# A change to a kernel

A Trainium2 kernel in raw Bass. Each change is traced through the code before it is run; then its result is given, and at the end why.

## The inputs

From the reference program:

~~~python
kernel_name = 'mk_conv_seq_d4_conv_nchw16_r4_045031'
~~~

The reference program's inputs, by name, type and shape:

~~~text
x: float32 [16, 16, 32, 32]
L0_conv_pn_g: float32 [1024]
L0_conv_pn_b: float32 [1024]
L0_conv_Wqk_p: float32 [1024, 2048]
L0_conv_Wv_p: float32 [1024, 1024]
L0_conv_conv_p_w: float32 [128, 1, 3, 3]
L0_conv_conv_p_b: float32 [128]
L0_conv_Wout_p: float32 [1024, 1024]
L0_conv_pln_g: float32 [1024]
L0_conv_pln_b: float32 [1024]
L0_conv_Wqk_w: float32 [1024, 2048]
L0_conv_wn_g: float32 [16384]
L0_conv_wn_b: float32 [16384]
L0_conv_Wv_w: float32 [16384, 1024]
L0_conv_conv_w_w: float32 [128, 1, 3, 3]
L0_conv_conv_w_b: float32 [128]
L0_conv_Wout_w: float32 [1024, 16384]
L1_conv_w1: float32 [16, 16, 3, 3]
L1_conv_b1: float32 [16]
L1_conv_w2: float32 [16, 16, 3, 3]
L1_conv_b2: float32 [16]
L2_conv_w1: float32 [16, 16, 3, 3]
L2_conv_b1: float32 [16]
L2_conv_w2: float32 [16, 16, 3, 3]
L2_conv_b2: float32 [16]
L3_conv_alpha_param: float32 []
L3_conv_beta_param: float32 []
~~~

## The kernel

This version passes the check below. Parts that the changes do not touch are left out, as marked.

~~~python
from contextlib import ExitStack
import concourse.bass as bass
from concourse import mybir
F32 = mybir.dt.float32
FR = mybir.dt.float32r
ALU = mybir.AluOpType
ACT = mybir.ActivationFunctionType
AX = mybir.AxisListType
P = 128
B, C, S = 16, 16, 32
HEADS = 8
PS = 8
PPW = S // PS
TOK = B * PPW * PPW
PD = PS * PS * C
WD = S * S * C
DH = PD // HEADS
KC = PD // P
TT = TOK // P
NBLK = TT * HEADS
BL = B // TT
G = 4
RG = S // G
WP = S + 2
ROWF = WP * B
ROW = S * B
NSLOT = 4
SLOTF = KC * 1024
PREFIX = ["q", "V0", "V1", "k", "V2", "V3", "V4", "v", "V5", "V6", "V7", "wq", "wk", "o"]
NV = WD // P // KC
NO = WD // 1024
V_FIRST = 8
STEPS = 10
NCH = 4
CC = C // NCH
HALF = ROW // 2
SLOTS = STEPS * NCH
LOOP_FROM = NCH + 3
LOOPS = (SLOTS + 1 - LOOP_FROM) // NCH
LOOP_END = LOOP_FROM + NCH * LOOPS
LN_EPS, D_EPS, DT = 1e-5, 1e-6, 0.01
LN2 = 0.6931471805599453
NCONV = 4
WB = 8
WAVES = S // WB
NPIECE = 4
QUAD = 32
def columns(w, layer):
    return (0 if w == 0 else WB * w - 1 - layer), (S if w == WAVES - 1 else WB * (w + 1) - 1 - layer)
def convs_after(s):
    if s == NO - 1:
        return [(WAVES - 1, layer) for layer in range(NCONV)]
    return [(w, s - G + 1 - G * w) for w in range(WAVES - 1) if 0 <= s - G + 1 - G * w < NCONV]
def halo_rows(eng, copy, shifts, w, layer, source, waits, halo_sem):
    a_, b_ = columns(w, layer)
    src, halo = source
    at = slice(a_ * B, b_ * B)
    cols = lambda part, g0, g1, dw: src[part, g0:g1, a_ + dw:b_ + dw, :].rearrange("p g w b -> p g (w b)")
    for semaphore, count in waits:
        eng.wait_ge(semaphore, count)
    for dw in shifts:
        copy(halo[dw * QUAD:(dw + 1) * QUAD, 1:G, at], cols(slice(P - QUAD, P), 0, G - 1, dw)).then_inc(halo_sem, 1)
    for n, dw in enumerate(shifts):
        eng.wait_ge(halo_sem, (w * NCONV + layer) * 2 * len(shifts) + n + 1)
        copy(halo[dw * QUAD:dw * QUAD + C, 0:G - 1, at], cols(slice(0, C), 1, G, dw)).then_inc(halo_sem, 1)
def pairs_done(w, layer, h):
    return (w * NCONV // 2 + layer // 2) * 2 + h + 1
PARAMS = [("pn_g", KC), ("pn_b", KC), ("pln_g", KC), ("pln_b", KC), ("wn_g", P), ("wn_b", P),
          ("cp_w", 9), ("cp_b", 1), ("cw_w", KC), ("cw_b", KC), ("conv_b", NCONV), ("alpha", 1), ("beta", 1),
          ("ident", P), ("mask", P), ("pool", P)]
COL, _at = {}, 0
for _n, _w in PARAMS:
    COL[_n] = (_at, _at + _w)
    _at += _w
NPARAM = _at
UX = ((1, "SV"), (-1, "-SV"))
UY = ((0, "2DV"), (1, "DV"), (-1, "DV"))
UXY = ((2, "DS"), (1, "2DS"), (-1, "-2DS"), (-2, "-DS"))
UYY = ((0, "6DD"), (1, "4DD"), (-1, "4DD"), (2, "DD"), (-2, "DD"))
UXX = ((0, "-2SS"), (2, "SS"), (-2, "SS"))
MATS = ["SV", "-SV", "DV", "2DV", "SS", "-2SS", "DS", "2DS", "-2DS", "-DS", "DD", "4DD", "6DD"]
NF = (S - 2) * B
EDGE_BANK = (3, 4, 0, 1)
NVM = 2 * len(MATS) * P
def build(nc, x_patch, x_window, x_conv, params, wqk_p, wv_p, wout_p, wqk_w, wv_w, wout_w,
          conv_band, conv_halo, vmats, edge, out):
    with ExitStack() as ctx:
        def sb(name, cols):
            return ctx.enter_context(nc.sbuf_tensor(name, [P, cols], F32))
        def sem(name):
            return ctx.enter_context(nc.semaphore(name))
        with ExitStack() as shared:
            vmr = shared.enter_context(nc.sbuf_tensor("vmr", [P, NVM], FR))
            u_parts = shared.enter_context(nc.sbuf_tensor("u_parts", [P, 2 * NCH * ROWF], FR))
        ring = sb("ring", NSLOT * SLOTF)
        prm = sb("prm", NPARAM)
# ... lines 97 to 100 left out
        reg_b = sb("reg_b", 2048)
# ... lines 102 to 107 left out
        bank = ctx.enter_context(nc.psum_tensor("bank", [P, 8, 512], F32))
        def par(name):
            a, b = COL[name]
            return prm[:, a:b]
# ... lines 112 to 128 left out
        at = [0]
        def sm(cols):
            at[0] += cols
            return small[:, at[0] - cols:at[0]]
        rstd_p, patch_part, patch_part2 = (reg_c[:, n * TOK:(n + 1) * TOK] for n in range(1, 4))
        wsum, wsq_sum, wrstd, pl_sum, pl_sq_sum, pl_rstd = (sm(B) for _ in range(6))
        pl = sm(KC * B)
        pl_sq = reg_f[:, 0:KC * B]
        pln = sm(KC * 2 * B)
        negmax, psum_exp, pinv = sm(NBLK), sm(NBLK), sm(NBLK)
        logit, lmax, wexp, wwt, omd, fct, line, ds, nds = (sm(2) for _ in range(9))
        eps_ln = sm(1)
        dst = sm(TOK // 4)
        wft = sm(KC * 2 * B)
        ld_patch, ld_prm, ld_win, ld_img = sem("ld_patch"), sem("ld_prm"), sem("ld_win"), sem("ld_img")
        ld_slot = [sem(f"ld_slot{r}") for r in range(NSLOT)]
        ld_band, ld_vm = sem("ld_band"), sem("ld_vm")
        pe = {n: sem("pe_" + n) for n in (
            "slot_used", "patch_mean", "patch_var", "win_mean", "pool", "win_var", "pl_mean", "pl_var", "qkv",
            "scores", "vt", "pt", "attn", "out", "ds", "conv", "fld1", "fld2", "edge", "chunk")}
        ve = {n: sem("ve_" + n) for n in (
            "order", "consts", "patch_part", "patch_centred", "fl", "win_sums", "win_centred", "win_sq_sums", "xw", "pl_sums",
            "pl_sq_sums", "pln", "negmax", "prob", "pf", "dsl", "stage", "conv", "bank_turn", "img",
            "clip1", "clip2", "num", "slope", "outer", "cross", "kh", "cliph", "diff", "clipd", "u", "pad", "fin", "halo", "u_in")}
        ac = {n: sem("ac_" + n) for n in (
            "order", "patch_sq", "patch_std", "fl", "win_sq", "win_std", "pl_std", "qkv", "vt", "exp", "pt", "rows",
            "wwk", "wv", "conv", "p2", "sqr", "lnw", "psq", "w15", "lnd", "inv", "beta", "x3", "hi", "halo", "u_in")}
        po = {n: sem("po_" + n) for n in ("zero", "stat", "bandz", "pick", "vm", "padz", "lo", "cxy", "m", "absum", "hn")}
        ld_last, st_out = [sem(f"ld_last{n}") for n in range(NPIECE)], sem("st_out")
        block = ctx.enter_context(nc.Block())
        stat = reg_e
        STATF = KC * B + B
        stat_v = [reg_e[:, 1024 + m * STATF:1024 + (m + 1) * STATF] for m in range(4)]
        CB = (RG + 2) * C
        bands = reg_c[:, 0:3 * NCONV * CB].rearrange("p (m n) -> p m n", n=CB)
        hmats = xw[:, 0:2 * NCONV * P].rearrange("p (m n) -> p m n", n=P)
        halo_of = {0: reg_e[:, :].rearrange("p (g n) -> p g n", g=G), 1: reg_f[:, :].rearrange("p (g n) -> p g n", g=G)}
        def halo_source(layer):
            return (xa4, halo_of[0]) if layer % 2 == 0 else (xb4, halo_of[1])
        def halo_waits(w, layer):
            if layer == 0:
                return [(ve["stage"], G * (w + 1)), (po["zero"], 4)]
            before = ve if layer % 2 == 0 else ac
            return [(before["conv"], pairs_done(w, layer - 1, 1))]
        la = [NVM + 2 * NCH * ROWF]
        def arena(cols):
            la[0] += cols
            return ring[:, la[0] - cols:la[0]]
        u = [reg_a[:, x * ROWF:(x + 1) * ROWF] for x in range(3)] + [reg_g[:, 0:ROWF]]
        u3 = lambda c: u[c].rearrange("p (w b) -> p w b", b=B)
        x3 = arena(NCH * ROW).rearrange("p (x n) -> p x n", x=NCH)
        edge_m = arena(P)
        dual = lambda cols: [arena(cols) for _ in range(2)]
        u_hi = [u_parts[:, c * ROWF:(c + 1) * ROWF] for c in range(NCH)]
        u_lo = [u_parts[:, (NCH + c) * ROWF:(NCH + c + 1) * ROWF] for c in range(NCH)]
        u_in = lambda c: u[c][:, B:(S + 1) * B]
        u_half = lambda c, half: u[c][:, B + half * HALF:B + (half + 1) * HALF]
        vm = ring[:, la[0]:la[0] + NVM]
        fld = dual(5 * NF)
        p2, cxy, mxy, slope = dual(NF), dual(NF), dual(NF), dual(NF)
        ab, abs_ = dual(2 * NF), dual(NF)
        num = dual(2 * NF)
        lnw, den = dual(NF), dual(2 * NF)
        kh = dual(2 * NF)
        hb, dif = ([reg_b[:, n * NF:(n + 1) * NF] for n in ns] for ns in ((0, 1), (2, 3)))
        assert la[0] <= NSLOT * SLOTF
        def bank_set(q):
            return 5 - 5 * q
        def fields_in(q, n, m=1):
            return bank[:, bank_set(q) + n:bank_set(q) + n + m, 0:NF]
        def mat(name, first):
            n = MATS.index(name) + (0 if first else len(MATS))
            return vmr[:, n * P:(n + 1) * P]
        def slot_ready(eng, k):
            eng.wait_ge(ld_slot[k % NSLOT], 16 * (k // NSLOT + 1))
        k0 = len(PREFIX)
        k1 = k0 + NV - V_FIRST
        U_PREFIX = V_FIRST + 2
        U_V = U_PREFIX + NV - V_FIRST
        U_ALL = U_V + NO
# ... lines 209 to 218 left out
        def _(sp):
            sp.dma_start(reg_a[:, :], x_patch).then_inc(ld_patch, 16)
            sp.dma_start(xw[:, 0:P * B], x_window).then_inc(ld_win, 16)
            vslot = 0
            for k, kind in enumerate(PREFIX + ["V"] * NSLOT):
                if k >= NSLOT:
                    sp.wait_ge(*released[k - NSLOT])
                if kind in ("q", "k"):
                    n0 = 0 if kind == "q" else PD
                    src = wqk_p.rearrange("(p k) n -> p k n", k=KC)[:, :, n0:n0 + PD]
                elif kind == "v":
                    src = wv_p.rearrange("(p k) n -> p k n", k=KC)
                elif kind == "o":
                    src = wout_p.rearrange("(h d) n -> d h n", d=DH)
                elif kind in ("wq", "wk"):
                    src = wqk_w[("wq", "wk").index(kind)].rearrange("p (k n) -> p k n", k=KC)
                else:
                    src = wv_w[vslot].rearrange("p (k n) -> p k n", k=KC)
                    vslot += 1
                sp.dma_start(slot[k % NSLOT], src).then_inc(ld_slot[k % NSLOT], 16)
            with sp.Fori(1, (NV - V_FIRST) // NSLOT) as i:
                for m in range(NSLOT):
                    sp.wait_ge(pe["slot_used"], i * NSLOT + (U_PREFIX + m - NSLOT + 1))
                    r = (k0 + m) % NSLOT
                    sp.dma_start(ring[:, r * SLOTF:(r + 1) * SLOTF], wv_w[i * NSLOT + (V_FIRST + m)]).then_inc(ld_slot[r], 16)
            with sp.Fori(0, NO // NSLOT - 1) as i:
                for m in range(NSLOT):
                    sp.wait_ge(pe["slot_used"], i * NSLOT + (U_V + m - NSLOT + 1))
                    r = (k1 + m) % NSLOT
                    sp.dma_start(ring[:, r * SLOTF:(r + 1) * SLOTF], wout_w[i * NSLOT + m]).then_inc(ld_slot[r], 16)
            for s_ in range(NO - NSLOT, NO):
                sp.wait_ge(pe["slot_used"], U_V + s_ - NSLOT + 1)
                r = (k1 + s_) % NSLOT
                if s_ < NO - 1:
                    sp.dma_start(ring[:, r * SLOTF:(r + 1) * SLOTF], wout_w[s_]).then_inc(ld_slot[r], 16)
            for n in range(NPIECE):
                sp.dma_start(ring[:, r * SLOTF + n * SLOTF // NPIECE:r * SLOTF + (n + 1) * SLOTF // NPIECE],
                             wout_w[NO - 1, :, n * SLOTF // NPIECE:(n + 1) * SLOTF // NPIECE]).then_inc(ld_last[n], 16)
            sp.wait_ge(pe["slot_used"], U_ALL)
            sp.dma_start(vm, vmats).then_inc(ld_vm, 16)
            sp.dma_start(edge_m, edge).then_inc(ld_vm, 16)
            for x in range(NCH):
                sp.wait_ge(ve["fin"], x + 1)
                sp.dma_start(out[x * P:(x + 1) * P, :], x3[:, x, :]).then_inc(st_out, 16)
            sp.wait_ge(st_out, 16 * NCH)
        @block.tensor
        def _(te):
            def used(ins):
                ins.then_inc(pe["slot_used"], 1)
            def all_sum(dst, src, ready, value, signal):
                te.wait_ge(ready, value)
                te.matmul(dst, ones[:, :], src, start=True, stop=True).then_inc(pe[signal], 1)
            def project_t(k, first, between=None):
                slot_ready(te, k)
# ... lines 273 to 286 left out
            def thin(k, lhs, b_, n0, start, stop, pieces=False):
                for c in range(KC):
                    if pieces and c % (KC // NPIECE) == 0:
                        te.wait_ge(ld_last[c // (KC // NPIECE)], 16)
                    for j in range(4):
                        ins = te.matmul(bank[32 * j:32 * j + 32, b_, n0:n0 + 256], lhs(c),
                                        slot[k % NSLOT][:, c, 256 * j:256 * j + 256],
                                        start=start and c == 0, stop=stop and c == KC - 1, skip_group_check=True)
                return ins
            def v_slot(s):
                k = PREFIX.index(f"V{s}")
                slot_ready(te, k)
                used(thin(k, lambda c: xw[:, (s * KC + c) * B:(s * KC + c) * B + 2 * B], 7, 0, s == 0, False))
# ... lines 300 to 306 left out
            def window_sums():
                te.wait_ge(ve["patch_centred"], 1)
                all_sum(bank[:, 0, 0:B], wsq_sum, ve["win_sq_sums"], 1, "win_var")
                all_sum(bank[:, 1, 0:B], pl_sum, ve["pl_sums"], 1, "pl_mean")
# ... lines 311 to 386 left out
            def conv(w, layer):
                a_, b_ = columns(w, layer)
                src, halo = halo_source(layer)
                out_ = lambda g: bank[:, g, 0:(b_ - a_) * B]
                for g in range(G):
                    if layer % 2:
                        te.wait_ge(ac["conv"], pairs_done(w, layer - 1, g // 2))
                    elif layer:
                        te.wait_ge(ve["conv"], pairs_done(w, layer - 1, g // 2))
                    elif w:
                        te.wait_ge(ve["conv"], pairs_done(w - 1, NCONV - 1, g // 2))
                    for dw in range(3):
                        te.matmul(out_(g), bands[:, layer * 3 + dw, C:C + P],
                                  src[:, g, a_ + dw:b_ + dw, :], start=(dw == 0), stop=False)
                te.wait_ge(ac["halo"], 2 * (w * NCONV + layer + 1))
                te.wait_ge(ve["halo"], 4 * (w * NCONV + layer + 1))
                for g in range(G):
                    te.matmul(out_(g), hmats[0:6 * C, layer + (NCONV if g == G - 1 else 0), :], halo[0:6 * C, g, a_ * B:b_ * B],
                              start=False, stop=True).then_inc(pe["conv"], 1)
            def chunk_rows(x, g, half):
                w0 = half * S // 2
                return te.matmul(bank[QUAD * g:QUAD * (g + 1), 4 + x, (1 - half) * HALF:(2 - half) * HALF],
                                 pick[:, x * QUAD:(x + 1) * QUAD],
                                 xa4[:, g, 1 + w0:1 + w0 + S // 2, :], start=True, stop=True, skip_group_check=True)
            for s_ in range(NO):
# ... lines 412 to 416 left out
                if s_ == NO - 1:
                    te.wait_ge(po["pick"], 1)
                    te.wait_ge(ve["conv"], pairs_done(WAVES - 2, NCONV - 1, 1))
                    for x in range(NCH):
                        te.wait_ge(ve["bank_turn"], NO + x + 1)
# ... lines 422 to 424 left out
                for w, layer in convs_after(s_):
# ... lines 426 to 429 left out
                    conv(w, layer)
            te.wait_ge(ac["u_in"], NCH)
            for h in range(2):
                te.wait_ge(ve["conv"], pairs_done(WAVES - 1, NCONV - 1, h))
                for x in range(NCH):
                    for g in (2 * h, 2 * h + 1):
                        ins = chunk_rows(x, g, 1)
                    if h:
                        ins.then_inc(pe["chunk"], 1)
            def stencil(dst, part, first, terms, high):
                p3 = part.rearrange("p (w b) -> p w b", b=B)
                for n, (off, m) in enumerate(terms):
                    last = te.matmul(dst[:, 0:NF], mat(m, first), p3[:, 2 + off:S + off, :],
                                     start=(high and n == 0), stop=(not high and n == len(terms) - 1))
                return last
            def fields(k, c, first, reuse):
                b1 = bank_set((c + 1) % 2)
                if first and c == 0:
                    te.wait_ge(ac["u_in"], NCH + 2)
                    te.wait_ge(ve["u_in"], 2)
                te.wait_ge(ac["hi"], k)
                if reuse:
                    te.wait_ge(ve["kh"], k - 2)
                for n, terms in enumerate((UX, UY, UXY)):
                    stencil(bank[:, b1 + n, :], u_hi[c], first, terms, True)
# ... lines 455 to 458 left out
                if reuse or c:
                    te.wait_ge(ve["clip2"], k - 1)
                for n, terms in enumerate((UYY, UXX)):
                    stencil(bank[:, 3 + n, :], u_hi[c], first, terms, True)
# ... lines 463 to 467 left out
                fields(c + 1, c, True, c >= 2)
            with te.Fori(1, STEPS) as i:
                for c in range(NCH):
                    fields(i * NCH + (c + 1), c, False, True)
            for x in range(NCH):
                if x < 2:
                    te.wait_ge(ve["clip2"], SLOTS)
                else:
                    te.wait_ge(ve["kh"], SLOTS - 1)
                te.wait_ge(ve["pad"], SLOTS - NCH + x + 1)
                te.matmul(bank[:, EDGE_BANK[x], :], edge_m, u_in(x), start=True, stop=True).then_inc(pe["edge"], 1)
        @block.vector
        def _(v):
            n_order = [0]
            def then(ins):
                n_order[0] += 1
                ins.then_inc(ve["order"], 1)
                v.wait_ge(ve["order"], n_order[0])
            def kb(row, k):
                return row.unsqueeze(1).to_broadcast([P, k, row.shape[1]])
# ... lines 488 to 498 left out
            then(v.tensor_scalar(mean, bank[:, 0, 0:TOK], 1.0 / PD, None, ALU.mult))
            v.tensor_tensor(fl, fl, kb(mean, KC), ALU.subtract).then_inc(ve["patch_centred"], 1)
            for w2 in range(2):
                ins = v.tensor_reduce(reg_g[:, w2 * 256:(w2 + 1) * 256],
# ... lines 503 to 518 left out
            v.wait_ge(pe["pool"], 1)
            v.tensor_tensor(xwk, xwk, kb(wsum, P), ALU.subtract).then_inc(ve["win_centred"], 1)
            for q in range(4):
                then(v.tensor_copy(pl[32 * q:32 * q + 32, :], bank[32 * q:32 * q + 32, 3, q * P:(q + 1) * P]))
# ... lines 523 to 536 left out
            then(v.tensor_tensor(xwk, xwk, par("wn_g").unsqueeze(2).to_broadcast([P, P, B]), ALU.mult))
            v.tensor_tensor(xwk, xwk, par("wn_b").unsqueeze(2).to_broadcast([P, P, B]), ALU.add).then_inc(ve["xw"], 1)
            v.wait_ge(ac["pl_std"], 1)
            then(v.reciprocal(pl_rstd, pl_rstd))
            then(v.tensor_tensor(pl3, pl3, kb(pl_rstd, KC), ALU.mult))
            then(v.tensor_tensor(pl3, pl3, par("pln_g").unsqueeze(2).to_broadcast([P, KC, B]), ALU.mult))
            v.tensor_tensor(pln.rearrange("p (k b) -> p k b", b=2 * B)[:, :, 0:B], pl3,
                            par("pln_b").unsqueeze(2).to_broadcast([P, KC, B]), ALU.add).then_inc(ve["pln"], 1)
            for n in range(4):
                v.wait_ge(pe["scores"], n + 1)
                if n == 0:
                    v.wait_ge(ac["qkv"], 12)
                then(v.scalar_tensor_tensor(prob[:, 4 * n:4 * n + 4, :],
                                            bank[:, n, :].rearrange("p (i k) -> p i k", k=P), DH ** -0.5,
                                            kb(par("mask"), 4), ALU.mult, ALU.add))
            v.tensor_reduce(negmax, prob, AX.X, ALU.max, negate=True).then_inc(ve["negmax"], 1)
            v.wait_ge(ac["vt"], 4)
            then(v.tensor_scalar(reg_g[:, :], reg_f[:, :], par("cp_w")[:, 4:5], par("cp_b"), ALU.mult, ALU.add))
# ... lines 555 to 588 left out
            v.wait_ge(pe["slot_used"], U_PREFIX)
            v.wait_ge(ac["wwk"], 1)
            qk = reg_b[:, 256:512]
            then(v.tensor_tensor(qk, bank[:, 6, 0:256], reg_b[:, 0:256], ALU.mult))
            then(v.tensor_reduce(logit, qk.rearrange("p (h d) -> p h d", h=2), AX.X, ALU.add))
            then(v.tensor_scalar(logit, logit, DH ** -0.5, None, ALU.mult))
            then(v.tensor_reduce(lmax, logit.unsqueeze(2), AX.X, ALU.max))
            v.tensor_tensor(logit, logit, lmax, ALU.subtract).then_inc(ve["dsl"], 1)
            v.wait_ge(ac["wwk"], 2)
            then(v.tensor_reduce(lmax, wexp.unsqueeze(2), AX.X, ALU.add))
            then(v.reciprocal(lmax, lmax))
# ... lines 600 to 609 left out
            then(v.tensor_scalar(reg_b[:, 0:64], ones[:, 0:64], ds[:, 0:1], None, ALU.mult))
            v.tensor_scalar(reg_b[:, 64:128], ones[:, 0:64], ds[:, 1:2], None, ALU.mult).then_inc(ve["dsl"], 1)
            v.wait_ge(pe["ds"], 1)
            for t in range(TT):
# ... lines 614 to 618 left out
            for t in range(TT):
# ... lines 620 to 623 left out
                v.tensor_tensor(xv, xv, tr.rearrange("p w (g b) -> p w g b", b=BL), ALU.add).then_inc(ve["img"], 1)
            v.wait_ge(ac["wv"], 1)
            wv_s, w0, t1, t2 = (reg_b[:, 256 * n:256 * n + 256] for n in range(4))
            for h in range(2):
# ... lines 628 to 635 left out
            v.tensor_tensor(wft, t1, t2, ALU.add).then_inc(ve["bank_turn"], NSLOT)
            def conv(w, layer):
                a_, b_ = columns(w, layer)
                for h in range(2):
                    v.wait_ge(pe["conv"], (w * NCONV + layer) * G + 2 * h + 2)
                    xv = xa4[:, 2 * h:2 * h + 2, 1 + a_:1 + b_, :]
                    v.scalar_tensor_tensor(
                        xv, bank[:, 2 * h:2 * h + 2, 0:(b_ - a_) * B].rearrange("p g (w b) -> p g w b", b=B),
                        par("conv_b")[:, layer:layer + 1], xv, ALU.add, ALU.add).then_inc(ve["conv"], 1)
            for s_ in range(NO):
                i, m = s_ // NSLOT, s_ % NSLOT
# ... lines 647 to 650 left out
                xv = xa4[:, m, 1 + WB * i:1 + WB * (i + 1), :]
                v.tensor_tensor(xv, xv, tr.rearrange("p (w b) -> p w b", b=2 * B)[:, :, 0:B],
                                ALU.add).then_inc(ve["stage"], 1)
                for w, layer in convs_after(s_):
                    halo_rows(v, v.tensor_copy, (1, 2), w, layer, halo_source(layer), halo_waits(w, layer), ve["halo"])
                    if layer % 2:
                        conv(w, layer)
            def f(par_, n, m=1):
                return fld[par_][:, n * NF:(n + m) * NF]
            def slot_step(k, q, c, new, old, end, first=False):
                n = 1 - q
                if old:
                    v.wait_ge(po["m"], k - 1)
                    v.tensor_tensor(num[n][:, 0:NF], mxy[n], fields_in(n, 2)[:, 0, :], ALU.subtract).then_inc(ve["num"], 1)
                if new:
                    v.wait_ge(pe["fld1"], k)
                    v.tensor_scalar(f(q, 0, 3).rearrange("p (x n) -> p x n", x=3), fields_in(q, 0, 3), 10.0, -10.0,
                                    ALU.min, ALU.max).then_inc(ve["clip1"], 1)
                if old:
                    v.wait_ge(ve["num"], k - 1)
                    v.wait_ge(po["hn"], k - 1)
                    v.wait_ge(ac["inv"], k - 1)
                    v.tensor_tensor(kh[n].rearrange("p (x n) -> p x n", x=2), num[n].rearrange("p (x n) -> p x n", x=2),
                                    fields_in(n, 0, 2), ALU.mult).then_inc(ve["kh"], 1)
                if new:
                    v.wait_ge(pe["fld2"], k)
                    v.tensor_scalar(f(q, 3, 2).rearrange("p (x n) -> p x n", x=2), bank[:, 3:5, 0:NF], 10.0, -10.0,
                                    ALU.min, ALU.max).then_inc(ve["clip2"], 1)
                    v.wait_ge(ac["sqr"], k)
                    v.scalar_tensor_tensor(slope[q], fields_in(q, 1)[:, 0, :], 1.0, p2[q],
                                           ALU.add, ALU.add).then_inc(ve["slope"], 1)
                    v.wait_ge(ve["clip2"], k)
                    v.scalar_tensor_tensor(ab[q].rearrange("p (x n) -> p x n", x=2), fields_in(q, 0, 2), 1.0,
                                           f(q, 3, 2).rearrange("p (x n) -> p x n", x=2),
                                           ALU.add, ALU.mult).then_inc(ve["outer"], 1)
                if end:
                    v.wait_ge(ac["beta"], k - 2)
                    v.scalar_tensor_tensor(dif[q], kh[q][:, 0:NF], par("alpha"), hb[q],
                                           ALU.mult, ALU.add).then_inc(ve["diff"], 1)
                if old:
                    v.wait_ge(ve["kh"], k - 1)
                    v.tensor_scalar(kh[n], kh[n], 5.0, -5.0, ALU.min, ALU.max).then_inc(ve["cliph"], 1)
                if end:
                    v.wait_ge(ve["diff"], k - 2)
                    v.tensor_scalar(dif[q], dif[q], 1.0, -1.0, ALU.min, ALU.max).then_inc(ve["clipd"], 1)
                if new:
                    v.wait_ge(po["cxy"], k)
                    v.scalar_tensor_tensor(cxy[q], cxy[q], -2.0, f(q, 2), ALU.mult, ALU.mult).then_inc(ve["cross"], 1)
                if end:
                    v.wait_ge(ve["clipd"], k - 2)
                    if first:
                        v.wait_ge(ac["x3"], k - 2)
                    inner = u[c][:, 2 * B:S * B]
                    v.scalar_tensor_tensor(inner, dif[q], DT, inner,
                                           ALU.mult, ALU.add).then_inc(ve["u"], 1)
                    v.wait_ge(ve["u"], k - 2)
                    v.tensor_copy(u3(c)[:, 1:S + 1:S - 1, :], u3(c)[:, 2:S:S - 3, :]).then_inc(ve["pad"], 1)
            for n in ("alpha", "beta"):
                then(v.scalar_tensor_tensor(par(n), par(n), -1.0, par(n), ALU.mult, ALU.max))
            for x in range(1, NCH, 2):
                v.wait_ge(pe["chunk"], NCH + x + 1)
                v.tensor_copy(u_half(x, 1), bank[:, 4 + x, 0:HALF]).then_inc(ve["u_in"], 1)
            finished = ((0,), (1,), (2, 3))
            for k in range(1, LOOP_FROM):
                slot_step(k, k % 2, (k - 3) % NCH, True, k > 1, k > 2, True)
            with v.Fori(1, LOOPS + 1) as i:
                for m in range(NCH):
                    slot_step(i * NCH + (m + 3), (m + 3) % 2, m, True, True, True)
            for k in range(LOOP_END, SLOTS + 3):
                slot_step(k, k % 2, (k - 3) % NCH, k <= SLOTS, k <= SLOTS + 1, True, False)
                for x in finished[k - SLOTS] if k >= SLOTS else ():
                    v.wait_ge(pe["edge"], x + 1)
                    v.wait_ge(ac["x3"], x + 1)
                    v.scalar_tensor_tensor(x3[:, x, :], bank[:, EDGE_BANK[x], :], 0.7, x3[:, x, :],
                                           ALU.mult, ALU.add).then_inc(ve["fin"], 1)
        @block.scalar
        def _(a):
            a.dma_start(prm[:, :], params).then_inc(ld_prm, 16)
            nc.scalar.preload_act_table_set("sqrt_and_others")
            a.wait_ge(ve["consts"], 1)
            a.wait_ge(ve["patch_centred"], 1)
            a.activation(reg_b[:, :], reg_a[:, :], ACT.Square).then_inc(ac["patch_sq"], 1)
            a.wait_ge(pe["patch_var"], 1)
            a.activation(rstd_p, bank[:, 1, 0:TOK], ACT.Sqrt, bias=eps_ln, scale=1.0 / PD).then_inc(ac["patch_std"], 1)
            a.wait_ge(ld_prm, 16)
            for c in range(KC):
                a.wait_ge(ve["fl"], c + 1)
                a.activation(fl[:, c, :], fl[:, c, :], ACT.Identity, bias=par("pn_b")[:, c:c + 1]).then_inc(ac["fl"], 1)
            a.wait_ge(ve["win_centred"], 1)
            a.activation(reg_g[:, :], xw[:, 0:P * B], ACT.Square).then_inc(ac["win_sq"], 1)
            for n in range(4):
                if n == 2:
                    a.wait_ge(pe["win_var"], 1)
                    a.activation(wrstd, bank[:, 0, 0:B], ACT.Sqrt, bias=eps_ln, scale=1.0 / WD).then_inc(ac["win_std"], 1)
                a.wait_ge(pe["qkv"], n + 1)
                a.activation(reg_c[:, n * 512:(n + 1) * 512], bank[:, 4 + n % 2, :], ACT.Copy).then_inc(ac["qkv"], 1)
            a.wait_ge(po["zero"], 1)
            a.dma_start(xa4[:, :, 1:S + 1, :], x_conv.rearrange("p (g w b) -> p g w b", g=G, b=B)).then_inc(ld_img, 16)
            for n in range(4):
                a.wait_ge(pe["qkv"], 4 + n + 1)
                a.activation(reg_d[:, n * 512:(n + 1) * 512], bank[:, 4 + n % 2, :], ACT.Copy).then_inc(ac["qkv"], 1)
            a.wait_ge(pe["pl_var"], 1)
            a.activation(pl_rstd, bank[:, 2, 0:B], ACT.Sqrt, bias=eps_ln, scale=1.0 / PD).then_inc(ac["pl_std"], 1)
            for n in range(4):
                a.wait_ge(pe["qkv"], 8 + n + 1)
                a.activation(reg_e[:, n * 512:(n + 1) * 512], bank[:, 4 + n % 2, :], ACT.Copy).then_inc(ac["qkv"], 1)
            for n in range(4):
                a.wait_ge(pe["vt"], n + 1)
                a.activation(reg_f[:, n * 512:(n + 1) * 512], bank[:, 4 + n % 2, :], ACT.Copy).then_inc(ac["vt"], 1)
            a.wait_ge(ve["negmax"], 1)
            for i in range(NBLK):
                a.activation(prob[:, i, :], prob[:, i, :], ACT.Exp, bias=negmax[:, i:i + 1],
                             accum_out=psum_exp[:, i:i + 1]).then_inc(ac["exp"], 1)
            for n in range(4):
                a.wait_ge(pe["pt"], n + 1)
                a.activation(reg_b[:, n * 512:(n + 1) * 512], bank[:, 4 + n % 2, :], ACT.Copy).then_inc(ac["pt"], 1)
            a.wait_ge(pe["slot_used"], U_PREFIX)
            a.activation(reg_b[:, 0:256], bank[:, 6, 256:512], ACT.Copy).then_inc(ac["wwk"], 1)
            a.wait_ge(ve["dsl"], 1)
            a.activation(wexp, logit, ACT.Exp).then_inc(ac["wwk"], 1)
            for n in range(4):
                a.wait_ge(pe["out"], n + 1)
                a.activation(reg_c[:, n * 512:(n + 1) * 512], bank[:, 4 + n % 2, :], ACT.Copy).then_inc(ac["rows"], 1)
            a.wait_ge(pe["slot_used"], U_V)
            a.wait_ge(ve["img"], TT)
            a.activation(reg_b[:, 0:256], bank[:, 7, 0:256], ACT.Copy).then_inc(ac["wv"], 1)
            nc.scalar.preload_act_table_set("natural_log_exp_and_others")
            for w, layer in [c for s_ in range(NO) for c in convs_after(s_)]:
                a_, b_ = columns(w, layer)
                halo_rows(a, lambda o, i: a.activation(o, i, ACT.Copy), (0,), w, layer, halo_source(layer),
                          halo_waits(w, layer), ac["halo"])
                if (w, layer) == (WAVES - 1, 0):
                    a.wait_ge(po["padz"], 2)
                    for x in range(NCH):
                        a.wait_ge(pe["chunk"], x + 1)
                        a.activation(u_half(x, 0), bank[:, 4 + x, HALF:2 * HALF], ACT.Copy).then_inc(ac["u_in"], 1)
                if layer % 2:
                    continue
                for h in range(2):
                    a.wait_ge(pe["conv"], (w * NCONV + layer) * G + 2 * h + 2)
                    a.activation(xb4[:, 2 * h:2 * h + 2, 1 + a_:1 + b_, :],
                                 bank[:, 2 * h:2 * h + 2, 0:(b_ - a_) * B].rearrange("p g (w b) -> p g w b", b=B),
                                 ACT.Relu, bias=par("conv_b")[:, layer:layer + 1]).then_inc(ac["conv"], 1)
            def u_there(c):
                a.wait_ge(ac["u_in"], NCH + c // 2 + 1)
                if c % 2:
                    a.wait_ge(ve["u_in"], c // 2 + 1)
            def high(k, c, later):
                if not later:
                    u_there(c)
                    a.activation(u_hi[c], u[c], ACT.Copy).then_inc(ac["hi"], 1)
                    return
                a.wait_ge(ve["pad"], k - NCH)
                a.wait_ge(pe["fld2"], k - NCH)
                a.activation(u_hi[c][:, B:(S + 1) * B], u_in(c), ACT.Copy).then_inc(ac["hi"], 1)
            def slot_step(k, q, new, end, c, first=False):
                if c is not None:
                    high(k + 1, c, not first or k >= NCH)
                if end:
                    a.wait_ge(ve["cliph"], k - 2)
                    a.activation(hb[q], kh[q][:, NF:2 * NF], ACT.Copy, scale=par("beta")).then_inc(ac["beta"], 1)
                if not new:
                    return
                a.wait_ge(ve["clip1"], k)
                a.activation(p2[q], fld[q][:, 0:NF], ACT.Square).then_inc(ac["p2"], 1)
                a.activation(fields_in(q, 0, 3), fld[q][:, 0:3 * NF].rearrange("p (x n) -> p x n", x=3),
                             ACT.Square).then_inc(ac["sqr"], 1)
                a.wait_ge(ve["slope"], k)
                a.activation(lnw[q], slope[q], ACT.Ln, bias=D_EPS).then_inc(ac["lnw"], 1)
                a.activation(den[q][:, 0:NF], slope[q], ACT.Square).then_inc(ac["psq"], 1)
                a.wait_ge(ac["lnw"], k)
                a.activation(den[q][:, NF:2 * NF], lnw[q], ACT.Exp, bias=LN2, scale=1.5).then_inc(ac["w15"], 1)
                a.wait_ge(ac["psq"], k)
                a.wait_ge(ac["w15"], k)
                a.activation(den[q], den[q], ACT.Ln, bias=D_EPS).then_inc(ac["lnd"], 1)
                a.wait_ge(ve["outer"], k)
                a.wait_ge(ac["lnd"], k)
                a.activation(fields_in(q, 0, 2), den[q].rearrange("p (x n) -> p x n", x=2), ACT.Exp,
                             scale=-1.0).then_inc(ac["inv"], 1)
                if first and k <= NCH:
                    a.activation(x3[:, k - 1, :], u_in(k - 1), ACT.Copy, scale=0.3).then_inc(ac["x3"], 1)
            for x in (0, 2):
                a.wait_ge(pe["chunk"], NCH + x + 1)
                a.activation(u_half(x, 1), bank[:, 4 + x, 0:HALF], ACT.Copy).then_inc(ac["u_in"], 1)
            high(1, 0, False)
            for k in range(1, LOOP_FROM):
                slot_step(k, k % 2, True, k > 2, k % NCH, True)
            with a.Fori(1, LOOPS + 1) as i:
                for m in range(NCH):
                    slot_step(i * NCH + (m + 3), (m + 3) % 2, True, True, (m + 3) % NCH)
            for k in range(LOOP_END, SLOTS + 3):
                slot_step(k, k % 2, k <= SLOTS, True, k % NCH if k < SLOTS else None)
        @block.gpsimd
        def _(p):
            p.memset(xa[:, :], 0.0).then_inc(po["zero"], 1)
            p.wait_ge(pe["scores"], 4)
            p.memset(reg_d[:, :], 0.0).then_inc(po["zero"], 1)
            p.wait_ge(pe["attn"], 4)
            p.wait_ge(ve["xw"], 1)
            for m in range(NSLOT):
                n = V_FIRST + m
                p.tensor_copy(stat_v[m], xw[:, n * KC * B:n * KC * B + STATF]).then_inc(po["stat"], 1)
# ... lines 853 to 877 left out
            p.memset(reg_a[:, :], 0.0).then_inc(po["padz"], 1)
            p.memset(reg_g[:, :], 0.0).then_inc(po["padz"], 1)
            p.wait_ge(ld_vm, 32)
            p.tensor_copy(vmr[:, :], vm).then_inc(po["vm"], 1)
            def low(k, c, later=True):
                p.wait_ge(ac["hi"], k)
                at = slice(B, (S + 1) * B) if later else slice(0, ROWF)
                p.tensor_tensor(u_lo[c][:, at], u[c][:, at], u_hi[c][:, at].bitcast(F32),
                                ALU.subtract).then_inc(po["lo"], 1)
            def slot_step(k, q, c, new, old, padded, later=True):
                n = 1 - q
                if old:
                    if padded:
                        p.wait_ge(ve["pad"], k - 3)
                    p.wait_ge(ve["cross"], k - 1)
                    p.tensor_tensor(abs_[n], ab[n][:, 0:NF], ab[n][:, NF:2 * NF], ALU.add).then_inc(po["absum"], 1)
                    p.wait_ge(po["absum"], k - 1)
                    p.tensor_tensor(num[n][:, NF:2 * NF], abs_[n], cxy[n], ALU.add).then_inc(po["hn"], 1)
                if c is not None:
                    low(k + 1, c, later)
                if new:
                    p.wait_ge(ve["clip1"], k)
                    p.tensor_tensor(cxy[q], fld[q][:, 0:NF], fld[q][:, NF:2 * NF], ALU.mult).then_inc(po["cxy"], 1)
                    p.wait_ge(ve["clip2"], k)
                    p.tensor_tensor(mxy[q], fld[q][:, 3 * NF:4 * NF], fld[q][:, 4 * NF:5 * NF], ALU.mult).then_inc(po["m"], 1)
            low(1, 0, False)
            for k in range(1, LOOP_FROM):
                slot_step(k, k % 2, k % NCH, True, k > 1, k > 3, k >= NCH)
            with p.Fori(1, LOOPS + 1) as i:
                for m in range(NCH):
                    slot_step(i * NCH + (m + 3), (m + 3) % 2, (m + 3) % NCH, True, True, True)
            for k in range(LOOP_END, SLOTS + 2):
                slot_step(k, k % 2, k % NCH if k < SLOTS else None, k <= SLOTS, True, True)
    return nc
def vertical_operators(np):
    sv = np.eye(S) * 2 + np.eye(S, k=1) + np.eye(S, k=-1)
    dv = np.eye(S, k=1) - np.eye(S, k=-1)
    edge = np.eye(S)
    edge[0], edge[S - 1] = edge[1], edge[S - 2]
    ops = {"SV": sv / 8, "DV": dv / 8, "SS": sv @ sv / 64, "DS": dv @ sv / 64, "DD": dv @ dv / 64}
    def op(name):
        factor = name[:-2]
        return {"": 1, "-": -1}.get(factor) or int(factor), ops[name[-2:]]
    four = lambda m: np.kron(m.T, np.eye(CC))
    mats = [four(op(n)[0] * op(n)[1]) for n in MATS] + [four(op(n)[0] * op(n)[1] @ edge) for n in MATS]
    return (np.concatenate(mats, 1).astype(np.float32), four(edge).astype(np.float32))
def kernel(**inputs):
# ... lines 925 to 948 left out
    cols = {
# ... lines 950 to 955 left out
        "conv_b": np.tile(conv_b.T, (RG, 1)),
# ... lines 957 to 966 left out
    for n in ("x_patch", "x_window", "x_conv", "params", "wqk_p", "wv_p", "wout_p", "wqk_w", "wv_w", "wout_w",
# ... lines 968 to 970 left out
        args.append(nc.dram_tensor(n, arrays[n].shape, F32, kind="ExternalInput").ap())
    args.append(nc.dram_tensor("out", (NCH * P, ROW), F32, kind="ExternalOutput").ap())
# ... lines 973 to 977 left out
~~~

## The check

Each version is built for the chip and then run in the instruction-level simulator with its race detector on. The run must end, and the outputs must be finite and agree with the reference within bounds. A version can fail by a data race, a semaphore race, a deadlock, NaN or inf, wrong values, a read of memory that it has not written, or a refusal by the build. The simulator fills memory that was never written with NaN and refuses most reads of bytes that still belong to an earlier tile. The race detector takes semaphore waits and drains, with what follows from them, as order. Queue order serves between TensorE's matmuls and transposes, except in the row-tile case below; on another engine it does not order a compute instruction's write after an earlier compute instruction's read, whatever the distance. It also counts as data races, when nothing orders them, two engines on one PSUM bank and 32-partition quadrant, reads included; two matmuls from different row tiles of one tiling mode into one bank and quadrant; and two Pool instructions in which different Q7 cores both read or both write the same 16 partitions, the cores being counted from each operand's start partition. A wait on an engine's compute instruction covers its earlier compute instructions. Most reads of SBUF or PSUM bytes last written under another tensor's name are refused, padding included.

## Change 1, to the kernel above

~~~diff
--- before.py
+++ after.py
@@ -139,6 +139,7 @@
         logit, lmax, wexp, wwt, omd, fct, line, ds, nds = (sm(2) for _ in range(9))
         eps_ln = sm(1)
         dst = sm(TOK // 4)
+        neg_ab, ten_ab, mid_ab = sm(2), sm(2), sm(1)
         wft = sm(KC * 2 * B)
         ld_patch, ld_prm, ld_win, ld_img = sem("ld_patch"), sem("ld_prm"), sem("ld_win"), sem("ld_img")
         ld_slot = [sem(f"ld_slot{r}") for r in range(NSLOT)]
@@ -149,10 +150,10 @@
         ve = {n: sem("ve_" + n) for n in (
             "order", "consts", "patch_part", "patch_centred", "fl", "win_sums", "win_centred", "win_sq_sums", "xw", "pl_sums",
             "pl_sq_sums", "pln", "negmax", "prob", "pf", "dsl", "stage", "conv", "bank_turn", "img",
-            "clip1", "clip2", "num", "slope", "outer", "cross", "kh", "cliph", "diff", "clipd", "u", "pad", "fin", "halo", "u_in")}
+            "clip1", "clipxy", "clip2", "num", "slope", "outer", "cross", "kh", "diff", "clipd", "u", "scales", "fin", "halo", "u_in")}
         ac = {n: sem("ac_" + n) for n in (
             "order", "patch_sq", "patch_std", "fl", "win_sq", "win_std", "pl_std", "qkv", "vt", "exp", "pt", "rows",
-            "wwk", "wv", "conv", "p2", "sqr", "lnw", "psq", "w15", "lnd", "inv", "beta", "x3", "hi", "halo", "u_in")}
+            "wwk", "wv", "conv", "p2", "sqr", "sqxy", "lnw", "psq", "w15", "lnd", "inv", "low_end", "ends", "x3", "pad", "hi", "halo", "u_in")}
         po = {n: sem("po_" + n) for n in ("zero", "stat", "bandz", "pick", "vm", "padz", "lo", "cxy", "m", "absum", "hn")}
         ld_last, st_out = [sem(f"ld_last{n}") for n in range(NPIECE)], sem("st_out")
         block = ctx.enter_context(nc.Block())
@@ -190,7 +191,8 @@
         num = dual(2 * NF)
         lnw, den = dual(NF), dual(2 * NF)
         kh = dual(2 * NF)
-        hb, dif = ([reg_b[:, n * NF:(n + 1) * NF] for n in ns] for ns in ((0, 1), (2, 3)))
+        up, ends = dual(2 * NF), dual(2 * NF)
+        dif = reg_b[:, 0:NF]
         assert la[0] <= NSLOT * SLOTF
         def bank_set(q):
             return 5 - 5 * q
@@ -474,7 +476,7 @@
                     te.wait_ge(ve["clip2"], SLOTS)
                 else:
                     te.wait_ge(ve["kh"], SLOTS - 1)
-                te.wait_ge(ve["pad"], SLOTS - NCH + x + 1)
+                te.wait_ge(ac["pad"], SLOTS - NCH + x + 1)
                 te.matmul(bank[:, EDGE_BANK[x], :], edge_m, u_in(x), start=True, stop=True).then_inc(pe["edge"], 1)
         @block.vector
         def _(v):
@@ -657,15 +659,14 @@
                         conv(w, layer)
             def f(par_, n, m=1):
                 return fld[par_][:, n * NF:(n + m) * NF]
-            def slot_step(k, q, c, new, old, end, first=False):
+            def slot_step(k, q, c, new, old, first=False):
                 n = 1 - q
-                if old:
-                    v.wait_ge(po["m"], k - 1)
-                    v.tensor_tensor(num[n][:, 0:NF], mxy[n], fields_in(n, 2)[:, 0, :], ALU.subtract).then_inc(ve["num"], 1)
                 if new:
                     v.wait_ge(pe["fld1"], k)
-                    v.tensor_scalar(f(q, 0, 3).rearrange("p (x n) -> p x n", x=3), fields_in(q, 0, 3), 10.0, -10.0,
+                    v.tensor_scalar(f(q, 0, 2).rearrange("p (x n) -> p x n", x=2), fields_in(q, 0, 2), 10.0, -10.0,
                                     ALU.min, ALU.max).then_inc(ve["clip1"], 1)
+                    v.tensor_scalar(fields_in(q, 2)[:, 0, :], fields_in(q, 2)[:, 0, :], 10.0, -10.0,
+                                    ALU.min, ALU.max).then_inc(ve["clipxy"], 1)
                 if old:
                     v.wait_ge(ve["num"], k - 1)
                     v.wait_ge(po["hn"], k - 1)
@@ -683,41 +684,45 @@
                     v.scalar_tensor_tensor(ab[q].rearrange("p (x n) -> p x n", x=2), fields_in(q, 0, 2), 1.0,
                                            f(q, 3, 2).rearrange("p (x n) -> p x n", x=2),
                                            ALU.add, ALU.mult).then_inc(ve["outer"], 1)
-                if end:
-                    v.wait_ge(ac["beta"], k - 2)
-                    v.scalar_tensor_tensor(dif[q], kh[q][:, 0:NF], par("alpha"), hb[q],
-                                           ALU.mult, ALU.add).then_inc(ve["diff"], 1)
+                    v.wait_ge(po["cxy"], k)
+                    v.wait_ge(ve["clipxy"], k)
+                    v.scalar_tensor_tensor(cxy[q], cxy[q], -2.0, fields_in(q, 2)[:, 0, :],
+                                           ALU.mult, ALU.mult).then_inc(ve["cross"], 1)
                 if old:
-                    v.wait_ge(ve["kh"], k - 1)
-                    v.tensor_scalar(kh[n], kh[n], 5.0, -5.0, ALU.min, ALU.max).then_inc(ve["cliph"], 1)
-                if end:
-                    v.wait_ge(ve["diff"], k - 2)
-                    v.tensor_scalar(dif[q], dif[q], 1.0, -1.0, ALU.min, ALU.max).then_inc(ve["clipd"], 1)
+                    v.wait_ge(ac["ends"], k - 1)
+                    v.scalar_tensor_tensor(dif, ends[n][:, 0:NF], mid_ab, ends[n][:, NF:2 * NF],
+                                           ALU.subtract, ALU.add).then_inc(ve["diff"], 1)
+                    v.wait_ge(ve["diff"], k - 1)
+                    v.tensor_scalar(dif, dif, 1.0, -1.0, ALU.min, ALU.max).then_inc(ve["clipd"], 1)
+                    v.wait_ge(ve["clipd"], k - 1)
+                    if first:
+                        v.wait_ge(ac["x3"], k - 1)
+                    inner = u[c][:, 2 * B:S * B]
+                    v.scalar_tensor_tensor(inner, dif, -DT, inner,
+                                           ALU.mult, ALU.add).then_inc(ve["u"], 1)
                 if new:
-                    v.wait_ge(po["cxy"], k)
-                    v.scalar_tensor_tensor(cxy[q], cxy[q], -2.0, f(q, 2), ALU.mult, ALU.mult).then_inc(ve["cross"], 1)
-                if end:
-                    v.wait_ge(ve["clipd"], k - 2)
-                    if first:
-                        v.wait_ge(ac["x3"], k - 2)
-                    inner = u[c][:, 2 * B:S * B]
-                    v.scalar_tensor_tensor(inner, dif[q], DT, inner,
-                                           ALU.mult, ALU.add).then_inc(ve["u"], 1)
-                    v.wait_ge(ve["u"], k - 2)
-                    v.tensor_copy(u3(c)[:, 1:S + 1:S - 1, :], u3(c)[:, 2:S:S - 3, :]).then_inc(ve["pad"], 1)
+                    v.wait_ge(po["m"], k)
+                    v.wait_ge(ac["sqxy"], k)
+                    v.tensor_tensor(num[q][:, 0:NF], mxy[q], fields_in(q, 2)[:, 0, :], ALU.subtract).then_inc(ve["num"], 1)
             for n in ("alpha", "beta"):
                 then(v.scalar_tensor_tensor(par(n), par(n), -1.0, par(n), ALU.mult, ALU.max))
+            both = prm[:, COL["alpha"][0]:COL["beta"][1]]
+            then(v.tensor_scalar(neg_ab, both, -1.0, None, ALU.mult))
+            then(v.tensor_scalar(ten_ab, both, 10.0, None, ALU.mult))
+            then(v.tensor_tensor(mid_ab, par("alpha"), par("beta"), ALU.add))
+            v.tensor_scalar(mid_ab, mid_ab, 5.0, None, ALU.mult).then_inc(ve["scales"], 1)
             for x in range(1, NCH, 2):
                 v.wait_ge(pe["chunk"], NCH + x + 1)
                 v.tensor_copy(u_half(x, 1), bank[:, 4 + x, 0:HALF]).then_inc(ve["u_in"], 1)
-            finished = ((0,), (1,), (2, 3))
+            v.wait_ge(ve["scales"], 1)
+            finished = ((0, 1), (2, 3))
             for k in range(1, LOOP_FROM):
-                slot_step(k, k % 2, (k - 3) % NCH, True, k > 1, k > 2, True)
+                slot_step(k, k % 2, (k - 2) % NCH, True, k > 1, True)
             with v.Fori(1, LOOPS + 1) as i:
                 for m in range(NCH):
-                    slot_step(i * NCH + (m + 3), (m + 3) % 2, m, True, True, True)
-            for k in range(LOOP_END, SLOTS + 3):
-                slot_step(k, k % 2, (k - 3) % NCH, k <= SLOTS, k <= SLOTS + 1, True, False)
+                    slot_step(i * NCH + (m + 3), (m + 3) % 2, (m + 1) % NCH, True, True)
+            for k in range(LOOP_END, SLOTS + 2):
+                slot_step(k, k % 2, (k - 2) % NCH, k <= SLOTS, True)
                 for x in finished[k - SLOTS] if k >= SLOTS else ():
                     v.wait_ge(pe["edge"], x + 1)
                     v.wait_ge(ac["x3"], x + 1)
@@ -795,29 +800,41 @@
                 a.wait_ge(ac["u_in"], NCH + c // 2 + 1)
                 if c % 2:
                     a.wait_ge(ve["u_in"], c // 2 + 1)
+            def pad(k, c):
+                a.wait_ge(ve["u"], k)
+                a.activation(u3(c)[:, 1:S + 1:S - 1, :], u3(c)[:, 2:S:S - 3, :], ACT.Copy).then_inc(ac["pad"], 1)
             def high(k, c, later):
                 if not later:
                     u_there(c)
                     a.activation(u_hi[c], u[c], ACT.Copy).then_inc(ac["hi"], 1)
                     return
-                a.wait_ge(ve["pad"], k - NCH)
+                pad(k - NCH, c)
+                a.wait_ge(ac["pad"], k - NCH)
                 a.wait_ge(pe["fld2"], k - NCH)
                 a.activation(u_hi[c][:, B:(S + 1) * B], u_in(c), ACT.Copy).then_inc(ac["hi"], 1)
-            def slot_step(k, q, new, end, c, first=False):
+            def slot_step(k, q, new, old, c, first=False):
+                n = 1 - q
                 if c is not None:
                     high(k + 1, c, not first or k >= NCH)
-                if end:
-                    a.wait_ge(ve["cliph"], k - 2)
-                    a.activation(hb[q], kh[q][:, NF:2 * NF], ACT.Copy, scale=par("beta")).then_inc(ac["beta"], 1)
+                if new:
+                    a.wait_ge(ve["clip1"], k)
+                    a.activation(p2[q], fld[q][:, 0:NF], ACT.Square).then_inc(ac["p2"], 1)
+                    a.activation(fields_in(q, 0, 2), fld[q][:, 0:2 * NF].rearrange("p (x n) -> p x n", x=2),
+                                 ACT.Square).then_inc(ac["sqr"], 1)
+                if old:
+                    a.wait_ge(ve["kh"], k - 1)
+                    a.activation(up[n], kh[n], ACT.Relu, bias=5.0).then_inc(ac["low_end"], 1)
+                    a.wait_ge(ac["low_end"], k - 1)
+                    a.activation(ends[n][:, 0:NF], up[n][:, 0:NF], ACT.Relu, bias=ten_ab[:, 0:1], scale=neg_ab[:, 0:1])
+                    a.activation(ends[n][:, NF:2 * NF], up[n][:, NF:2 * NF], ACT.Relu, bias=ten_ab[:, 1:2],
+                                 scale=neg_ab[:, 1:2]).then_inc(ac["ends"], 1)
                 if not new:
                     return
-                a.wait_ge(ve["clip1"], k)
-                a.activation(p2[q], fld[q][:, 0:NF], ACT.Square).then_inc(ac["p2"], 1)
-                a.activation(fields_in(q, 0, 3), fld[q][:, 0:3 * NF].rearrange("p (x n) -> p x n", x=3),
-                             ACT.Square).then_inc(ac["sqr"], 1)
                 a.wait_ge(ve["slope"], k)
                 a.activation(lnw[q], slope[q], ACT.Ln, bias=D_EPS).then_inc(ac["lnw"], 1)
                 a.activation(den[q][:, 0:NF], slope[q], ACT.Square).then_inc(ac["psq"], 1)
+                a.wait_ge(ve["cross"], k)
+                a.activation(fields_in(q, 2)[:, 0, :], fields_in(q, 2)[:, 0, :], ACT.Square).then_inc(ac["sqxy"], 1)
                 a.wait_ge(ac["lnw"], k)
                 a.activation(den[q][:, NF:2 * NF], lnw[q], ACT.Exp, bias=LN2, scale=1.5).then_inc(ac["w15"], 1)
                 a.wait_ge(ac["psq"], k)
@@ -833,13 +850,18 @@
                 a.wait_ge(pe["chunk"], NCH + x + 1)
                 a.activation(u_half(x, 1), bank[:, 4 + x, 0:HALF], ACT.Copy).then_inc(ac["u_in"], 1)
             high(1, 0, False)
+            a.wait_ge(ve["scales"], 1)
             for k in range(1, LOOP_FROM):
-                slot_step(k, k % 2, True, k > 2, k % NCH, True)
+                slot_step(k, k % 2, True, k > 1, k % NCH, True)
             with a.Fori(1, LOOPS + 1) as i:
                 for m in range(NCH):
                     slot_step(i * NCH + (m + 3), (m + 3) % 2, True, True, (m + 3) % NCH)
-            for k in range(LOOP_END, SLOTS + 3):
+            for k in range(LOOP_END, SLOTS + 2):
                 slot_step(k, k % 2, k <= SLOTS, True, k % NCH if k < SLOTS else None)
+                if k > SLOTS - 2:
+                    pad(k - 1, (k - 2) % NCH)
+                if k == SLOTS - 2:
+                    pad(SLOTS - 3, 0)
         @block.gpsimd
         def _(p):
             p.memset(xa[:, :], 0.0).then_inc(po["zero"], 1)
@@ -884,11 +906,11 @@
                 at = slice(B, (S + 1) * B) if later else slice(0, ROWF)
                 p.tensor_tensor(u_lo[c][:, at], u[c][:, at], u_hi[c][:, at].bitcast(F32),
                                 ALU.subtract).then_inc(po["lo"], 1)
-            def slot_step(k, q, c, new, old, padded, later=True):
+            def slot_step(k, q, c, new, old, after, later=True):
                 n = 1 - q
                 if old:
-                    if padded:
-                        p.wait_ge(ve["pad"], k - 3)
+                    if after:
+                        p.wait_ge(ve["u"], k - 2)
                     p.wait_ge(ve["cross"], k - 1)
                     p.tensor_tensor(abs_[n], ab[n][:, 0:NF], ab[n][:, NF:2 * NF], ALU.add).then_inc(po["absum"], 1)
                     p.wait_ge(po["absum"], k - 1)
@@ -902,7 +924,7 @@
                     p.tensor_tensor(mxy[q], fld[q][:, 3 * NF:4 * NF], fld[q][:, 4 * NF:5 * NF], ALU.mult).then_inc(po["m"], 1)
             low(1, 0, False)
             for k in range(1, LOOP_FROM):
-                slot_step(k, k % 2, k % NCH, True, k > 1, k > 3, k >= NCH)
+                slot_step(k, k % 2, k % NCH, True, k > 1, k > 2, k >= NCH)
             with p.Fori(1, LOOPS + 1) as i:
                 for m in range(NCH):
                     slot_step(i * NCH + (m + 3), (m + 3) % 2, (m + 3) % NCH, True, True, True)
~~~

### Trace

1. Hunks in order.
 - `neg_ab, ten_ab, mid_ab` take 5 columns of `small` before `wft`.
 - Semaphores: ve loses `cliph` and `pad`, gains `clipxy` and `scales`. ac loses `beta`, gains `sqxy`, `low_end`, `ends` and `pad`.
 - `hb` and the two `dif` buffers go. `up` and `ends`, dual(2*NF) each, join the arena, and `dif = reg_b[:, 0:NF]`.
 - Tensor: the edge matmul waits on `ac["pad"]`.
 - Vector `slot_step`: the third field is clipped in PSUM, `num` moves to the slot's end, clip/scale of kh is replaced by `ends`, and the `u` update moves one slot earlier. `x3` is now waited at `k - 1`. Calls use `(k - 2) % NCH`; the tail ends at SLOTS+1.
 - Scalar: `pad`, split squares, two Relu stages, `sqxy`, new tail.
 - Pool: `ve["pad"], k - 3` becomes `ve["u"], k - 2`.

2. Arena space. NF = 480, ROWF = 544, NVM = 3328. Start 3328 + 4352 = 7680. x3 makes 9728, edge_m 9856, fld 14656, p2/cxy/mxy/slope 18496, ab and abs_ 21376, num 23296, lnw and den 26176, kh 28096, up and ends 31936. The bound is 4 * 8192 = 32768, so the assert holds. `small` needs 867 + 5 = 872 columns; its width is in left-out lines. New semaphores add a net three.

3. Does the new arithmetic give the old update? `up = relu(kh + 5)`, and `ends = relu(10a - a*up)` with a = |alpha| or |beta| is a*(5 - clip(kh)). Subtracting `mid_ab` = 5(alpha+beta) and adding the second end gives -(alpha*clip + beta*clip). The factor `-DT` restores the sign. The scalars are made with `then`, and `ve["scales"]` is waited on both engines. `bias=5.0` is a float, as `bias=D_EPS` and `bias=LN2` are; the Trainium skill's ScalarE page describes immediate scale and bias, and lists relu in every table set. Values agree.

4. PSUM, third field. k odd uses banks 0-2, k even 5-7. `clipxy`(k) follows `pe["fld1"]`. `cross` waits `ve["clipxy"], k`. `sqxy` on Scalar waits `ve["cross"], k`. `num` waits `ac["sqxy"], k`. Scalar's `sqr` writes only fields 0 and 1 after `clip1`, while Vector may be in the third bank: different banks. The Tensor rewrite at slot k+2 waits `ve["kh"], k`, and kh(k) is issued after num(k) on Vector, so it is covered. No collision here.

5. Buffer reuse. `num[q]` is written at slot k; kh(k-2) read it at slot k-1. Just before, Vector waits `ac["ends"], k - 1`, and Scalar had waited `ve["kh"], k - 1`, so the read is over. `dif` is now single: diff(k) in slot k+1 follows `ac["ends"], k`, which follows kh(k), issued after u(k-1). `up[n]` and `ends[n]` are rewritten two slots later behind `ve["kh"]`, which sits behind Vector's earlier ends wait and its diff read. `kh[n]` is rewritten after ends(k-2) was awaited in slot k-1. These close.

6. Does `pad` hit the right chunk? Slot k handles chunk (k-1)%4. `high(5, 0, True)` at Scalar k = 4 does `pad(1, 0)` after `ve["u"] >= 1`, the update of slot 1, chunk 0. A middle one, k = 10: high(11, 2) does pad(7, 2), and slot 7 is chunk 2. The tail: high's last call is at k = 39, high(40, 3), pad(36, 3). At k = 38 `pad(37, 0)` is meant, but LOOP_END is to be resolved: LOOPS = (41 - 7)//4 = 8, LOOP_END = 7 + 32 = 39. The tail is k = 39, 40, 41.

7. With that, the tail's `if k == SLOTS - 2` is k == 38, never reached in range(39, 42). The condition `k > SLOTS - 2` holds at 39, 40 and 41 and gives pad(38, 1), pad(39, 2), pad(40, 3). Is SLOTS 40? STEPS * NCH = 10 * 4 = 40. So pad(37, 0) is missing: calls are 1 to 36 from high, then three, total 39. Tensor waits `ac["pad"], SLOTS - NCH + x + 1`, that is 37, 38, 39, 40. The last, 40 for x = 3, is never met. Chunk 0 would also miss its last pad. That is a hang at the end, independent of what happens earlier.

8. First trips of Vector. Calls for k = 1..6 pass `first=True`, since LOOP_FROM = 7. With old true, `if first: v.wait_ge(ac["x3"], k - 1)`. Values: k = 2 waits 1, k = 3 waits 2, k = 4 waits 3, k = 5 waits 4, k = 6 waits 5. Who increments? Scalar: `if first and k <= NCH:` then `.then_inc(ac["x3"], 1)`, at k = 1..4 only. The count stops at 4. The removed code waited `k - 2`, at most 4 at k = 6, which was met.

9. Can anything else raise `x3` to 5? The Scalar loop and tail pass `first` as its default False, and no other printed line increments `ac["x3"]`. So Vector stops for ever in slot 6, before `u` of slot 5. Scalar may go on until it needs `ve["slope"], 7`, and `num`(6) never comes, so kh(6), the outer fields and everything behind them stall.

10. Is there an earlier cycle? Slot k: Scalar does `sqr`(k) before waiting `ve["kh"], k - 1`, and Vector issues kh(k-1) before waiting `ac["sqr"], k`. kh needs `po["hn"], k - 1`, where Pool waits `ve["u"], k - 2` and `ve["cross"], k - 1`, both from Vector slot k-1. Pool then waits hi(k+1), issued at the head of Scalar slot k on `ve["u"], k - 3`. No cycle in slots 1 to 5.

11. Is there a race in slots 1 to 5? Pad at k = 4 writes edge columns of `u[0]` that x3(1) on Scalar read; it waits `ve["u"] >= 1`, and Vector's u(1) waited `ac["x3"], 1`. The hi(1) read is behind `fld1`. Pool's low(1) read is ordered through Tensor, in the left-out part of `fields`. `ends` and `up` lie over ring slot 3, whose matmuls precede `fld1` on Tensor. Nothing open is met first.

12. Weighing. The `x3` wait for 5 with four increments is certain on every schedule and comes at Vector slot 6. The missing pad(37, 0) leaves `ac["pad"]` at 39 and would hang the end too, but is met later. Forecast: the run hangs with Vector waiting on `ac["x3"]`.

Verdict before the run: it deadlocks (chance of passing: 2 in 100).

### Result

The version deadlocked.

~~~text
DeadlockException: Deadlock detected!
simulate(): machine quiescent with 43 timeline(s) still parked — deadlock:
  core 0 I-163: parked on SemWait { wait: SyncWait { sync_type: semaphore, id: 162, ant_name: Some("ve_fin"), wait_mode: sem_ge_imm, wait_value: Some(1), wait_reg: None }, receive_overhead_ns: 0 }
  core 0 I-2204: parked on SemWait { wait: SyncWait { sync_type: semaphore, id: 157, ant_name: Some("ve_kh"), wait_mode: sem_ge_reg, wait_value: None, wait_reg: Some("PE_tmp_2120") }, receive_overhead_ns: 29 }
~~~

## Trying a fix

Steps 8 and 9 found it: Vector waits `ac["x3"]` for 5, four arrive. Hence `ve_kh`, with likely 6 in `PE_tmp_2120`, and `ve_fin` 1 stay unmet. Step 7's unreachable `pad(SLOTS - 3, 0)` is a second hang and is mended too.

~~~diff
--- before.py
+++ after.py
@@ -696,5 +696,5 @@
                     v.tensor_scalar(dif, dif, 1.0, -1.0, ALU.min, ALU.max).then_inc(ve["clipd"], 1)
                     v.wait_ge(ve["clipd"], k - 1)
-                    if first:
+                    if first and k <= NCH + 1:
                         v.wait_ge(ac["x3"], k - 1)
                     inner = u[c][:, 2 * B:S * B]
@@ -859,8 +859,8 @@
             for k in range(LOOP_END, SLOTS + 2):
                 slot_step(k, k % 2, k <= SLOTS, True, k % NCH if k < SLOTS else None)
+                if k == SLOTS - 1:
+                    pad(SLOTS - 3, 0)
                 if k > SLOTS - 2:
                     pad(k - 1, (k - 2) % NCH)
-                if k == SLOTS - 2:
-                    pad(SLOTS - 3, 0)
         @block.gpsimd
         def _(p):
~~~

Vector waits for 1 to 4 at k = 2 to 5; u of slot 5 rewrites chunk 0, whose `x3` read was awaited at k = 2. The pads come to 36 plus 4, in order, so the edge waits for 37 to 40 match chunks 0 to 3. No later wait closes a cycle. What remains is a hidden race in slots never reached or in left-out lines, or a wrong value; both look unlikely. Chance of passing: 87 in 100.

The patched version passed the check.

The run confirms that both mended places together pass; neither was run alone, and the version was not run on a chip. The patch cures the fault. The dropped fifth wait gives up no order, as Vector has already waited for 4, and the four last pads now reach Tensor in chunk order. No overlap and no part of the change is given up.

## Why change 1 failed

The rule comes from the code: a `wait_ge` passes only if enough increments come. Before the change the update ran a slot later and waited `k - 2`, at most 4, which the four `ac["x3"]` increments met.

The second fault falls under the same rule. Tensor's wait for `SLOTS - NCH + x + 1` needs 40 pads, so every special case of the unrolled tail has to name a k inside its range. Earlier, Vector made a pad in every update, so no pad needed a special case.

A chip would hang as well, since no instruction supplies the fifth increment.

The trace in hindsight. The forecast was right, by the real cause. Steps 8 and 9 decided it. Step 9 has one false detail, "Scalar may go on until it needs `ve["slope"], 7`": Scalar stops earlier in slot 7, at `a.wait_ge(ve["clip1"], k)` with k = 7, because Vector never starts that slot. Step 7's count of 39 pads holds. The patched version makes pads 37 and 38 at k = 39. Its pass supports the space and value checks of steps 2 and 3. Step 2 left the width of `small` open, and step 11 rested partly on left-out lines of `fields`.

To carry over. When a pipeline stage moves one slot earlier, recount every wait in the peeled first slots against the increments its producer really makes, and check that each special case in the tail names a k inside the tail's range.
